# A change to a kernel

A Trainium2 kernel in Tile for eight cores. Each change is traced through the code before it is run; then its result is given, and at the end why.

## The inputs

From the reference program:

~~~python
kernel_name = 'mk_xattn_ffn_d1_seqx_r4_8b2873'
~~~

The reference program's inputs, by name, type and shape, before any split over the cores:

~~~text
x: bfloat16 [32, 128, 256]
ctx_768: bfloat16 [32, 128, 192]
L0_xattn_Wq: bfloat16 [256, 256]
L0_xattn_bq: bfloat16 [256]
L0_xattn_Wk: bfloat16 [192, 256]
L0_xattn_bk: bfloat16 [256]
L0_xattn_Wv: bfloat16 [192, 256]
L0_xattn_bv: bfloat16 [256]
L0_xattn_Wo: bfloat16 [256, 256]
L0_xattn_bo: bfloat16 [256]
L0_ffn_clip_x: bfloat16 [1]
L0_ffn_clip_down: bfloat16 [1]
L0_ffn_w_gate: bfloat16 [704, 256]
L0_ffn_w_up: bfloat16 [704, 256]
L0_ffn_w_down: bfloat16 [256, 704]
~~~

## The kernel

This version passes the check below.

~~~python
import numpy as np
from concourse.libnrt import get_dma_mask_from_physical, logical_to_physical_core_id
import concourse.tile as tile
from concourse import bass, mybir
F32 = mybir.dt.float32
BF16 = mybir.dt.bfloat16
I8 = mybir.dt.int8
AF = mybir.ActivationFunctionType
OP = mybir.AluOpType
AX = mybir.AxisListType
ET = mybir.EngineType
GROUPS = [list(range(8))]
B, T, C, CK, H, D, I = 4, 128, 256, 192, 16, 16, 704
NT = B * T
IR = I // 8
HR = C // 8
ITILES = [(t, 128) for t in range(5)] + [(5, 64)]
MAGIC = 12582912.0
EPS = 1e-5
def input_shard_spec():
    ax = ("core_a", "core_b", "hbm")
    return {
        "x": (ax, None, None),
        "ctx_768": (ax, None, None),
        "L0_ffn_w_gate": (ax, None),
        "L0_ffn_w_up": (ax, None),
        "L0_ffn_w_down": (ax, None),
    }
def kernel(tc, ins, outs):
    nc = tc.nc
    out = outs[0]
    from contextlib import ExitStack
    V, A, P, PE = nc.vector, nc.scalar, nc.gpsimd, nc.tensor
    with ExitStack() as es:
        cst = es.enter_context(tc.sbuf_pool(name="cst", bufs=1))
        sb = es.enter_context(tc.sbuf_pool(name="sb", bufs=1))
        wk = es.enter_context(tc.sbuf_pool(name="wk", bufs=3))
        es.enter_context(tc.manual_schedule(engines={ET.PE, ET.Activation, ET.DVE, ET.Pool, ET.SP}))
        xt = [cst.tile([128, 2, C], BF16, name=f"xt{h}") for h in range(2)]
        ct = [cst.tile([128, 2, CK], BF16, name=f"ct{h}") for h in range(2)]
        wq = cst.tile([128, 2, C], BF16, name="wq")
        bq = cst.tile([1, C], BF16, name="bq")
        wk_ = cst.tile([97, 2, C], BF16, name="wk_")
        wv_ = cst.tile([97, 2, C], BF16, name="wv_")
        wo = cst.tile([128, 2, C], BF16, name="wo")
        bo = cst.tile([128, C], BF16, name="bo")
        clips = cst.tile([1, 2], BF16, name="clips")
        wgu = cst.tile([IR, 2, C], BF16, name="wgu")
        wd = cst.tile([HR, I], BF16, name="wd")
        V.memset(bo[:], 0.0)
        A.dma_start(out=ct[0][:], in_=ins["ctx_768"][0:2].rearrange("b q c -> q b c"))
        nc.sync.dma_start(out=xt[0][:], in_=ins["x"][0:2].rearrange("b q c -> q b c"))
        nc.sync.dma_start(out=xt[1][:], in_=ins["x"][2:4].rearrange("b q c -> q b c"))
        A.dma_start(out=wk_[0:96, :, :], in_=ins["L0_xattn_Wk"].rearrange("(t p) n -> p t n", p=96))
        nc.sync.dma_start(out=wk_[96:97, 1, :], in_=ins["L0_xattn_bk"][None, :])
        nc.sync.dma_start(out=wq[:], in_=ins["L0_xattn_Wq"].rearrange("(t p) n -> p t n", p=128))
        nc.sync.dma_start(out=bq[:], in_=ins["L0_xattn_bq"][None, :])
        nc.sync.dma_start(out=wv_[0:96, :, :], in_=ins["L0_xattn_Wv"].rearrange("(t p) n -> p t n", p=96))
        nc.sync.dma_start(out=wv_[96:97, 1, :], in_=ins["L0_xattn_bv"][None, :])
        nc.sync.dma_start(out=ct[1][:], in_=ins["ctx_768"][2:4].rearrange("b q c -> q b c"))
        nc.sync.dma_start(out=wo[:], in_=ins["L0_xattn_Wo"].rearrange("(t p) n -> p t n", p=128))
        nc.sync.dma_start(out=bo[0:1, :], in_=ins["L0_xattn_bo"][None, :])
        A.preload_act_table_set("natural_log_exp_and_others")
        ident = cst.tile([128, 128], BF16, name="ident")
        identf = cst.tile([128, 128], F32, name="identf")
        mask = cst.tile([128, 2], F32, name="mask")
        warm = cst.tile([128, 512], BF16, name="warm")
        eps_t = cst.tile([128, 1], F32, name="eps_t")
        ones_b = cst.tile([1, 256], BF16, name="ones_b")
        ones_k = cst.tile([128, 128], BF16, name="ones_k")
        cT = sb.tile([97, 2, NT], BF16, name="cT")
        Va = sb.tile([128, B, H, D + 1], BF16, name="Va")
        P.memset(ident[:], 0.0)
        P.affine_select(ident[:], ident[:], [[-1, 128]], OP.not_equal, 1.0, 0, 1)
        V.memset(warm[:], 0.0)
        V.memset(cT[96:97, :, :], 1.0)
        V.memset(eps_t[:], EPS)
        V.memset(ones_b[:], 1.0)
        P.memset(ones_k[:], 1.0)
        V.tensor_reduce(
            mask[:], ident[:].rearrange("p (g a e) -> p a g e", g=4, a=2), AX.XY, OP.add
        )
        P.memset(Va[:, :, :, D : D + 1], 1.0)
        P.dma_start(out=wgu[:, 0, :], in_=ins["L0_ffn_w_gate"][:, :])
        P.dma_start(out=wgu[:, 1, :], in_=ins["L0_ffn_w_up"][:, :])
        P.dma_start(out=wd[:], in_=ins["L0_ffn_w_down"][:, :])
        P.dma_start(out=clips[:, 0:1], in_=ins["L0_ffn_clip_x"][None, :])
        P.dma_start(out=clips[:, 1:2], in_=ins["L0_ffn_clip_down"][None, :])
        P.tensor_copy(identf[:], ident[:])
        xn = sb.tile([128, B, C], BF16, name="xn")
        xnT = sb.tile([128, 2, NT], BF16, name="xnT")
        QT = sb.tile([128, 2, NT], BF16, name="QT")
        Km = sb.tile([128, 2, 2, NT], BF16, name="Km")
        st1 = sb.tile([128, B, 6], F32, name="st1")
        mv1 = sb.tile([128, B, 2], F32, name="mv1")
        rs1 = sb.tile([128, B], F32, name="rs1")
        qb = sb.tile([128, 2], F32, name="qb")
        kraw = sb.tile([128, 2, 2 * T], BF16, name="kraw")
        def rstd_of(rs, mv):
            A.activation(rs, mv, AF.Ln, bias=eps_t[:])
            A.activation(rs, rs, AF.Exp, scale=-0.5)
        x1 = sb.tile([128, B, C], F32, name="x1")
        xn2 = sb.tile([128, B, C], F32, name="xn2")
        amx = sb.tile([128, B + 1], F32, name="amx")
        wdq = sb.tile([HR, I], BF16, name="wdq")
        msg = sb.tile([128, 4, IR], BF16, name="msg")
        msgd = sb.tile([128, 6, HR], BF16, name="msgd")
        ev = sb.tile([128, 4, 8, IR], BF16, name="ev")
        evd = sb.tile([128, 8, 6, HR], BF16, name="evd")
        P.memset(msgd[:], 0.0)
        krow = cst.tile([1, 2, 128], F32, name="krow")
        xq = sb.tile([128, 2, NT], BF16, name="xq")
        xq8 = sb.tile([128, 2, NT], I8, name="xq8")
        xTs = sb.tile([128, 2, 2 * T], F32, name="xTs")
        hT = sb.tile([128, 6, NT], BF16, name="hT")
        amh = sb.tile([128, 2, 6], F32, name="amh")
        V.memset(amh[:], 0.0)
        V.memset(hT[64:128, 5, :], 0.0)
        psA = es.enter_context(tc.psum_pool(name="psA", bufs=1))
        if True:
            def ps(shape, dt, name, tag, bufs):
                return psA.tile(shape, dt, name=name, tag=tag, bufs=bufs)
            misc = lambda shape, dt, name: ps(shape, dt, name, "misc", 1)
            def warm_up(n, w, cols=512):
                for _ in range(n):
                    PE.matmul(w[:, 0:cols], lhsT=warm[:, 0:128], rhs=warm[:, 0:cols], start=True, stop=True)
            def ctx_T(h):
                p = misc([96, 2, 2 * T], BF16, "cps")
                for bb in range(2):
                    for kt in range(2):
                        PE.transpose(p[:, kt, bb * T : (bb + 1) * T], ct[h][:, bb, kt * 96 : (kt + 1) * 96], ident[:])
                A.copy(cT[0:96, :, h * 256 : (h + 1) * 256], p[:])
            def k_mm(h, p, t):
                hs = slice(h * 256, (h + 1) * 256)
                cs = slice(t * 128, (t + 1) * 128)
                PE.matmul(p, lhsT=wk_[0:96, 0, cs], rhs=cT[0:96, 0, hs], start=True, stop=False)
                PE.matmul(p, lhsT=wk_[:, 1, cs], rhs=cT[:, 1, hs], start=False, stop=True)
            def k_evac(h, p, t, par, act):
                o = Km[:, t, par, h * 256 : (h + 1) * 256]
                if act:
                    A.activation(o, p, AF.Copy, scale=mask[:, par : par + 1])
                else:
                    V.tensor_scalar(o, p, mask[:, par : par + 1], None, OP.mult)
            def v_mm(h):
                p = misc([128, 2, C], F32, "vps")
                for bb in range(2):
                    ts = slice((2 * h + bb) * T, (2 * h + bb + 1) * T)
                    PE.matmul(p[:, bb, :], lhsT=cT[0:96, 0, ts], rhs=wv_[0:96, 0, :], start=True, stop=False)
                    PE.matmul(p[:, bb, :], lhsT=cT[:, 1, ts], rhs=wv_[:, 1, :], start=False, stop=True)
                A.copy(Va[:, 2 * h : 2 * h + 2, :, 0:D], p[:].rearrange("p b (h d) -> p b h d", d=D))
            def ln1_stats(h, bb):
                V.bn_stats(st1[:, 2 * h + bb, :], xt[h][:, bb, :])
                V.bn_aggr(mv1[:, 2 * h + bb, :], st1[:, 2 * h + bb, :])
            def ln1_rstd(h):
                rstd_of(rs1[:, 2 * h : 2 * h + 2], mv1[:, 2 * h : 2 * h + 2, 1])
            def x_T(h, p, kt):
                for bb in range(2):
                    PE.transpose(p[:, bb * T : (bb + 1) * T], xn[:, 2 * h + bb, kt * 128 : (kt + 1) * 128], ident[:])
            def q_bias():
                p = ps([128, 2], F32, "qbp", "ST", 3)
                for t in range(2):
                    PE.matmul(p[:, t : t + 1], lhsT=bq[:, t * 128 : (t + 1) * 128], rhs=ones_b[:, 0:1], start=True, stop=True)
                V.tensor_scalar(qb[:], p[:], 0.25, None, OP.mult)
            def q_mm(h, p, t):
                hs = slice(h * 256, (h + 1) * 256)
                cs = slice(t * 128, (t + 1) * 128)
                for kt in range(2):
                    PE.matmul(p, lhsT=wq[:, kt, cs], rhs=xnT[:, kt, hs], start=kt == 0, stop=kt == 1)
            U = {}
            def rows(u):
                b, r = divmod(u, 4)
                return slice(b * T, (b + 1) * T), slice(32 * r, 32 * r + 32)
            def scores(us, ut):
                mms = [[], []]
                for u in us:
                    U[u] = {"S": ps([128, 4, T], F32, "S", "S", 2)}
                for u in ut:
                    U[u]["ST"] = ps([128, 4, T], F32, "ST", "ST", 3)
                for t in range(2):
                    for u in us:
                        ts, rs_ = rows(u)
                        mms[t].append((U[u]["S"][:, 2 * t : 2 * t + 2, :], QT[rs_, t, ts], Km[rs_, t, :, ts], dict(start=True, stop=True)))
                    for j in (2 * t, 2 * t + 1):
                        for u in ut:
                            ts, rs_ = rows(u)
                            mms[t].append((
                                U[u]["ST"][:, j, :], Km[rs_, j // 2, j % 2, ts], QT[rs_, j // 2, ts],
                                dict(start=j == 0, stop=False, skip_group_check=True),
                            ))
                for o, l, r_, kw in mms[0] + mms[1]:
                    PE.matmul(o, lhsT=l, rhs=r_, **kw)
            def S_max(u):
                m = wk.tile([128, 4], BF16, name="m", bufs=4)
                V.tensor_reduce(m[:], U[u]["S"][:], AX.X, OP.max, negate=True)
                U[u]["m"] = m
            def m_mm(u):
                ST, m = U[u]["ST"], U[u]["m"]
                for j in range(4):
                    PE.matmul(
                        ST[:, j, :], lhsT=m[:, j : j + 1].to_broadcast([128, 128]), rhs=ident[:],
                        start=False, stop=True, skip_group_check=True,
                    )
            def exp(u):
                PT = wk.tile([128, 4, T], BF16, name="PT", bufs=4)
                A.activation(PT[:], U[u]["ST"][:], AF.Exp)
                U[u]["PT"] = PT
            O, X = {}, {}
            def PV(u):
                b, r = divmod(u, 4)
                if r == 0:
                    O[b] = ps([128, H, D + 1], F32, "O", "O", 2)
                for j in range(4):
                    h = 8 * (j // 2) + 2 * r + (j % 2)
                    PE.matmul(O[b][:, h, :], lhsT=U[u]["PT"][:, j, :], rhs=Va[:, b, h, :], start=True, stop=True)
            def c1_rec(b):
                rec = wk.tile([128, H, 1], F32, name="rec")
                V.reciprocal(rec[:], O[b][:, :, D : D + 1])
                X.setdefault(b, {})["rec"] = rec
            def c1_mul(b):
                On = wk.tile([128, H, D], BF16, name="On")
                V.tensor_tensor(On[:], O[b][:, :, 0:D], X[b]["rec"][:].to_broadcast([128, H, D]), OP.mult)
                X[b]["On"] = On
            def c2(b):
                p = ps([128, 2, T], BF16, "oT_ps", *(("misc", 1) if b < 2 else ("O", 2)))
                oT = wk.tile([128, 2, T], BF16, name="oT")
                On = X[b]["On"][:].rearrange("p h d -> p (h d)")
                for t in range(2):
                    PE.transpose(p[:, t, :], On[:, t * 128 : (t + 1) * 128], ident[:])
                A.copy(oT[:], p[:])
                X[b]["oT"] = oT
            def c3a(b):
                xp = ps([128, C], F32, "xp", *(("misc", 1) if b < 2 else ("S", 2)))
                PE.matmul(xp[:], lhsT=ident[:], rhs=xt[b // 2][:, b % 2, :], start=True, stop=False)
                PE.matmul(xp[:], lhsT=ones_k[:], rhs=bo[:], start=False, stop=False)
                X.setdefault(b, {})["xp"] = xp
            def c3b(b):
                for t in range(2):
                    PE.matmul(X[b]["xp"][:], lhsT=X[b]["oT"][:, t, :], rhs=wo[:, t, :], start=False, stop=t == 1)
            def c4_stats(b):
                X[b]["st"] = wk.tile([128, 6], F32, name="st2")
                V.bn_stats(X[b]["st"][:], x1[:, b, :] if b == 0 else X[b]["xp"][:])
            def c4_aggr(b):
                X[b]["mv"] = wk.tile([128, 2], F32, name="mv2")
                V.bn_aggr(X[b]["mv"][:], X[b]["st"][:])
            def c4_copy(b):
                A.copy(x1[:, b, :], X[b]["xp"][:])
            def c4_rstd(b):
                rs2 = wk.tile([128, 1], F32, name="rs2")
                rstd_of(rs2[:], X[b]["mv"][:, 1:2])
                X[b]["rs"] = rs2
            def c4_nb(b):
                nb2 = wk.tile([128, 1], F32, name="nb2")
                P.tensor_scalar(nb2[:], X[b]["mv"][:, 0:1], -1.0, X[b]["rs"][:], OP.mult, OP.mult)
                X[b]["nb"] = nb2
            def c4_xn2(b):
                P.tensor_scalar(xn2[:, b, :], x1[:, b, :], X[b]["rs"][:], X[b]["nb"][:], OP.mult, OP.add)
            def c4_max(b):
                V.tensor_reduce(amx[:, b : b + 1], xn2[:, b, :], AX.X, OP.max, apply_absolute_value=True)
            W = {}
            am = wk.tile([IR, 3], F32, name="am_w", bufs=1)
            sc = wk.tile([IR, 3], F32, name="sc_w", bufs=1)
            inv = wk.tile([IR, 3], F32, name="inv_w", bufs=1)
            V.memset(am[:], 1.0)
            def w_absmax_gu():
                V.tensor_reduce(am[:, 0:2], wgu[:], AX.X, OP.max, apply_absolute_value=True)
            def w_absmax_d():
                V.tensor_reduce(am[0:HR, 2:3], wd[:], AX.X, OP.max, apply_absolute_value=True)
            def w_scale(c):
                V.tensor_scalar(sc[:, c], am[:, c], 1.0 / 127.0, None, OP.mult)
            def w_inv(c):
                V.reciprocal(inv[:, c], sc[:, c])
            GU, DN = slice(0, 2), slice(2, 3)
            gq = sb.tile([IR, 2, C], BF16, name="gq")
            def w_quant():
                for g in range(2):
                    tmp = wk.tile([IR, C], F32, name="tmp_gu", bufs=2)
                    P.tensor_scalar(tmp[:], wgu[:, g, :], inv[:, g : g + 1], MAGIC, OP.mult, OP.add)
                    P.tensor_scalar(gq[:, g, :], tmp[:], -MAGIC, sc[:, g : g + 1], OP.add, OP.mult)
            def w_quant_d():
                tmp = wk.tile([HR, I], F32, name="tmp_d", bufs=1)
                P.tensor_scalar(tmp[:], wd[:], inv[0:HR, 2:3], MAGIC, OP.mult, OP.add)
                P.tensor_scalar(wdq[:], tmp[:], -MAGIC, sc[0:HR, 2:3], OP.add, OP.mult)
            def w_T():
                p = misc([128, 4, IR], BF16, "wps")
                for g in range(2):
                    for kt in range(2):
                        PE.transpose(p[:, 2 * g + kt, :], gq[:, g, kt * 128 : (kt + 1) * 128], ident[0:IR, 0:IR])
                A.copy(msg[:], p[:])
            def w_Td():
                p = misc([128, 6, HR], BF16, "wpd")
                for t, n in ITILES:
                    PE.transpose(p[0:n, t, :], wdq[:, t * 128 : t * 128 + n], ident[0:HR, 0:HR])
                A.copy(msgd[:, 0:5, :], p[:, 0:5, :])
                A.copy(msgd[0:64, 5, :], p[0:64, 5, :])
            def w_send():
                with tc.collective(replica_groups=GROUPS, shared_outs=[ev[:], evd[:]], sems=2) as cc:
                    r0, r1 = cc.sems
                    inc = cc.remote_dma_broadcast_einops(ev[:], msg[:], remote_sem=r0, repeat="R p g f -> S p g R f")
                    incd = cc.remote_dma_broadcast_einops(evd[:], msgd[:], remote_sem=r1, repeat="R p t f -> S p R t f")
                    cc.wait_inc(r0, inc, acquire=[ev[:]])
                    cc.wait_inc(r1, incd, acquire=[evd[:]])
            def bn1(b):
                V.bn_stats(st1[:, b, :], xt[b // 2][:, b % 2, :])
            def ag1(b):
                V.bn_aggr(mv1[:, b, :], st1[:, b, :])
            def xn1(b):
                V.tensor_scalar(xn[:, b, :], xt[b // 2][:, b % 2, :], mv1[:, b, 0:1], rs1[:, b : b + 1], OP.subtract, OP.mult)
            wps = ps([128, 512], F32, "warmp", "ST", 3)
            warm_up(6, wps)
            cp = [ps([96, 2 * T], BF16, "cps", "O", 2) for _ in range(2)]
            for kt in range(2):
                for bb in range(2):
                    PE.transpose(cp[kt][:, bb * T : (bb + 1) * T], ct[0][:, bb, kt * 96 : (kt + 1) * 96], ident[:])
            warm_up(1, wps)
            ln1_stats(0, 0)
            ln1_stats(0, 1)
            ln1_rstd(0)
            bn1(2)
            A.copy(cT[0:96, 0, 0:256], cp[0][:])
            V.tensor_copy(cT[0:96, 1, 0:256], cp[1][:])
            xn1(0)
            xn1(1)
            bn1(3)
            kp = [ps([128, 2 * T], F32, "kps", "S", 2) for _ in range(2)]
            k_mm(0, kp[0][:], 0)
            xp_ = [ps([128, 2 * T], BF16, "xps", "O", 2) for _ in range(2)]
            x_T(0, xp_[0], 0)
            x_T(0, xp_[1], 1)
            k_mm(0, kp[1][:], 1)
            k_evac(0, kp[0][:], 0, 0, True)
            V.tensor_copy(xnT[:, 0, 0:256], xp_[0][:])
            q_bias()
            A.copy(xnT[:, 1, 0:256], xp_[1][:])
            k_evac(0, kp[0][:], 0, 1, True)
            k_evac(0, kp[1][:], 1, 0, False)
            ag1(2)
            ag1(3)
            k_evac(0, kp[1][:], 1, 1, False)
            qp = [ps([128, 2 * T], F32, "qps", "O", 2), ps([128, 2 * T], F32, "qps2", "O", 2)]
            for t in range(2):
                q_mm(0, qp[t][:], t)
            A.activation(QT[:, 0, 0:256], qp[0][:], AF.Identity, bias=qb[:, 0:1], scale=0.25)
            V.tensor_scalar(QT[:, 1, 0:256], qp[1][:], 0.25, qb[:, 1:2], OP.mult, OP.add)
            ln1_rstd(1)
            xn1(2)
            xn1(3)
            v_mm(0)
            kinv = cst.tile([1, 2], F32, name="kinv")
            def k0():
                A.activation(kinv[:], clips[:], AF.Exp, scale=-1.0)
            def k1():
                V.tensor_scalar(kinv[:], kinv[:], 127.0, 127.0, OP.mult, OP.add)
            def k2():
                V.reciprocal(kinv[:], kinv[:])
            def k3():
                V.tensor_copy(krow[:], kinv[:].unsqueeze(2).to_broadcast([1, 2, 128]))
            def run(tab, u):
                for f, *args in tab.get(u, []):
                    f(*args)
            def k_half1():
                p = ps([128, 2, 2 * T], F32, "kps1", "O", 2)
                for t in range(2):
                    k_mm(1, p[:, t, :], t)
                A.copy(kraw[:], p[:])
            def k_mask(b):
                for par in range(2):
                    ts, hs = slice(b * T, (b + 1) * T), slice((b - 2) * T, (b - 1) * T)
                    P.tensor_scalar(Km[:, :, par, ts], kraw[:, :, hs], mask[:, par : par + 1], None, OP.mult)
            def x_half1():
                p = ps([128, 2, 2 * T], BF16, "xps1", "O", 2)
                for kt in range(2):
                    x_T(1, p[:, kt, :], kt)
                A.copy(xnT[:, :, 256:512], p[:])
            def q_half1():
                p = misc([128, 2, 2 * T], F32, "qps1")
                for t in range(2):
                    q_mm(1, p[:, t, :], t)
                for t in range(2):
                    A.activation(QT[:, t, 256:512], p[:, t, :], AF.Identity, bias=qb[:, t : t + 1], scale=0.25)
            EARLY = {0: [(ctx_T, 1), (x_half1,)]}
            MID = {1: [(w_inv, DN), (w_quant_d,), (k_mask, 2)], 2: [(w_scale, GU)]}
            LATE = {
                0: [(q_half1,), (k_half1,), (w_absmax_d,), (w_scale, DN)],
                1: [(v_mm, 1), (w_absmax_gu,)],
                2: [(w_inv, GU), (w_quant,), (k_mask, 3), (w_Td,), (k0,)],
                3: [(c1_rec, 0), (c1_mul, 0), (w_T,), (w_send,)],
                4: [(k1,), (c2, 0)],
                5: [(c1_rec, 1), (k2,), (c1_mul, 1), (c3a, 0), (c3b, 0), (c4_copy, 0)],
                6: [(k3,), (c2, 1)],
                7: [(c1_rec, 2), (c4_stats, 0), (c1_mul, 2), (c4_aggr, 0), (c3a, 1), (c3b, 1), (c4_rstd, 0), (c4_nb, 0), (c4_xn2, 0)],
            }
            scores((0, 1), (0, 1))
            for p in range(8):
                a_, b_ = 2 * p, 2 * p + 1
                S_max(a_)
                run(MID, p)
                S_max(b_)
                run(EARLY, p)
                scores((a_ + 2, b_ + 2) if p < 7 else (), (a_, b_) if p else ())
                m_mm(a_)
                exp(a_)
                m_mm(b_)
                exp(b_)
                if p:
                    PV(a_ - 2)
                    PV(a_ - 1)
                run(LATE, p)
            xT = [ps([128, 2, 2 * T], F32, "xT", "ST", 3) for _ in range(2)]
            def xn2_T(b):
                for t in range(2):
                    PE.transpose(xT[b // 2][:, t, (b % 2) * T : (b % 2 + 1) * T], xn2[:, b, t * 128 : (t + 1) * 128], identf[:])
            def c4_xn2_act(b):
                A.activation(xn2[:, b, :], X[b]["xp"][:], AF.Identity, bias=X[b]["nb"][:], scale=X[b]["rs"][:])
            wps = ps([128, 512], F32, "warmp", "ST", 3)
            PV(14)
            c3a(2)
            c2(2)
            PV(15)
            c1_rec(3)
            c4_stats(1)
            c3a(3)
            c4_copy(1)
            c3b(2)
            c1_mul(3)
            c4_aggr(1)
            c2(3)
            c4_rstd(1)
            xn2_T(0)
            c4_stats(2)
            warm_up(1, wps)
            c4_max(0)
            c4_aggr(2)
            c3b(3)
            c4_nb(1)
            c4_xn2(1)
            c4_rstd(2)
            warm_up(3, wps)
            c4_nb(2)
            c4_stats(3)
            c4_xn2_act(2)
            xn2_T(1)
            mm = wk.tile([128, 2], F32, name="mm", bufs=1)
            c4_aggr(3)
            c4_rstd(3)
            c4_nb(3)
            V.tensor_reduce(mm[:, 0:1], X[3]["xp"][:], AX.X, OP.max)
            c4_max(1)
            V.tensor_reduce(mm[:, 1:2], X[3]["xp"][:], AX.X, OP.min)
            c4_max(2)
            V.tensor_scalar(amx[:, 3:5], mm[:], X[3]["mv"][:, 0:1], X[3]["rs"][:], OP.subtract, OP.mult)
            xn2_T(2)
            c4_copy(2)
            warm_up(5, wps)
        def max_send(am, nm, behind):
            mine = cst.tile([1, 1], F32, name="mine" + nm)
            every = cst.tile([1, 8], F32, name="every" + nm)
            a1 = cst.tile([128, 1], F32, name="a1" + nm)
            V.tensor_reduce(a1[:], am, AX.X, OP.max, apply_absolute_value=True)
            behind()
            p1 = ps([1, 128], F32, "p1", "O", 2)
            PE.transpose(p1[:], a1[:], identf[:])
            V.tensor_reduce(mine[:], p1[:], AX.X, OP.max)
            with tc.collective(replica_groups=GROUPS, shared_outs=[every[:]], sems=1) as cc:
                (recv,) = cc.sems
                inc = cc.remote_dma_broadcast_einops(every[:], mine[:], remote_sem=recv, repeat="R p f -> S p (R f)")
                cc.wait_inc(recv, inc, acquire=[every[:]])
            return every
        def max_scale(every, k, nm):
            p2 = ps([128, 8], F32, "p2", "O", 2)
            PE.matmul(p2[:], lhsT=k, rhs=every[:], start=True, stop=True)
            s = cst.tile([128, 1], F32, name="s" + nm)
            inv = cst.tile([128, 1], F32, name="inv" + nm)
            V.tensor_reduce(s[:], p2[:], AX.X, OP.max)
            V.reciprocal(inv[:], s[:])
            return s, inv
        def behind_x():
            c4_xn2_act(3)
            A.copy(xTs[:], xT[0][:])
            c4_copy(3)
            A.preload_act_table(AF.Silu)
        everyx = max_send(amx[:], "x", behind_x)
        xn2_T(3)
        warm_up(1, wps)
        sx, invx = max_scale(everyx, krow[:, 0, :], "x")
        warm_up(4, wps)
        V.tensor_scalar(xq8[:, :, 0:256], xTs[:], invx[:], None, OP.mult)
        V.tensor_copy(xq[:, :, 0:256], xq8[:, :, 0:256])
        A.activation(xq8[:, :, 256:512], xT[1][:], AF.Copy, scale=invx[:])
        A.copy(xq[:, :, 256:512], xq8[:, :, 256:512])
        hmin = wk.tile([128, NT], BF16, name="hmin", bufs=1)
        if True:
            def h_min(t, n):
                V.tensor_scalar(hmin[0:n, :], hT[0:n, t, :], 1.0, None, OP.mult, OP.min, accum_out=amh[0:n, 1, t : t + 1])
            for t, n in ITILES:
                G = ps([128, NT], F32, "G", *(("S", 2) if t < 3 else ("ST", 3) if t < 5 else ("S", 2)))
                Up = ps([128, NT], F32, "Up", *(("O", 2) if t % 3 < 2 else ("misc", 1)))
                isl = slice(t * 128, t * 128 + n)
                for g, Pt in ((0, G), (1, Up)):
                    for hs in (slice(0, 256), slice(256, 512)) if t == 0 else (slice(0, 512),):
                        for kt in range(2):
                            PE.matmul(
                                Pt[0:n, hs], lhsT=ev[:, 2 * g + kt, :, :].rearrange("p r f -> p (r f)")[:, isl],
                                rhs=xq[:, kt, hs], start=kt == 0, stop=kt == 1,
                            )
                sg = wk.tile([128, NT], F32, name="sg")
                A.activation(sg[0:n, :], G[0:n, :], AF.Silu, scale=sx[0:n, :])
                V.tensor_tensor_reduce(
                    hT[0:n, t, :], Up[0:n, :], sg[0:n, :], sx[0:n, :], -3.0e38, OP.mult, OP.max, accum_out=amh[0:n, 0, t : t + 1]
                )
                if t:
                    h_min(t - 1, 128)
            h_min(5, 64)
        ot = sb.tile([128, B, C], BF16, name="ot")
        every = sb.tile([128, 8, B, C], BF16, name="every")
        hq8 = sb.tile([128, 6, NT], I8, name="hq8")
        hq = sb.tile([128, 6, NT], BF16, name="hq")
        if True:
            wps = ps([128, 512], F32, "warmp", "S", 2)
            warm_up(7, wps)
            everyh = max_send(amh[:].rearrange("p a t -> p (a t)"), "h", lambda: None)
            warm_up(3, wps)
            sh, invh = max_scale(everyh, krow[:, 1, :], "h")
            warm_up(6, wps)
            yps = []
            for b in range(B):
                ts = slice(b * T, (b + 1) * T)
                V.tensor_scalar(hq8[:, :, ts], hT[:, :, ts], invh[:], None, OP.mult)
                A.copy(hq[:, 0:4, ts], hq8[:, 0:4, ts])
                P.tensor_copy(hq[:, 4:6, ts], hq8[:, 4:6, ts])
                yp = ps([128, C], F32, "yp", *(("O", 2) if b < 2 else ("misc", 1) if b == 2 else ("ST", 3)))
                for t, n in ITILES:
                    PE.matmul(yp[:], lhsT=hq[0:n, t, ts], rhs=evd[0:n, :, t, :], start=t == 0, stop=t == 5)
                yps.append(yp)
            for b in range(B):
                V.scalar_tensor_tensor(ot[:, b, :], yps[b][:], sh[:], x1[:, b, :], OP.mult, OP.add)
            out_b = out.rearrange("(r b) q c -> b q r c", b=B)
            with tc.collective(replica_groups=GROUPS, shared_outs=[every[:]], sems=B) as cc:
                for arm in tc.SwitchCoreId([ET.Pool, ET.SP, ET.Activation], n=128):
                    r = arm.logical % 8
                    phys = [logical_to_physical_core_id(arm.logical - r + k, arm.node_id_4) for k in range(8)]
                    masks = [get_dma_mask_from_physical(p, phys[0]) for p in phys]
                    if r == 0:
                        cc.wait_entry_barrier(synchronizes=[])
                    for b in range(B):
                        if r:
                            cc.remote_dma(
                                every[:, r, b, :], ot[:, b, :], remote_sem=cc.sems[b],
                                pid=phys[0] % 8, routing_id=arm.pa.rid, dma_engine_mask=masks[r],
                            )
                        else:
                            inc = sum(bin(m).count("1") for m in masks[1:])
                            cc.wait_inc(cc.sems[b], inc, acquire=[every[:, :, b, :]])
                            A.dma_start(out=out[b], in_=ot[:, b, :])
                            nc.sync.dma_start(out=out_b[b][:, 1:8, :], in_=every[:, 1:8, b, :])
~~~

## The check

Each version is built for the chip and then run in the instruction-level simulator with its race detector on. The run must end, and the outputs must be finite and agree with the reference within bounds. A version can fail by a data race, a semaphore race, a deadlock, NaN or inf, wrong values, a read of memory that it has not written, or a refusal by the build. The simulator fills memory that was never written with NaN and refuses most reads of bytes that still belong to an earlier tile. Tile gives a tile its slot at its first write; tiles of one tag take their slots in the order in which the code first writes them, while other ready work may be reordered; a deadlock over slots is found when the kernel is built.

## Change 1, to the kernel above

~~~diff
--- before.py
+++ after.py
@@ -17,6 +17,7 @@
 ITILES = [(t, 128) for t in range(5)] + [(5, 64)]
 MAGIC = 12582912.0
 EPS = 1e-5
+CLAMP = 10000.0
 def input_shard_spec():
     ax = ("core_a", "core_b", "hbm")
     return {
@@ -167,6 +168,7 @@
                 for kt in range(2):
                     PE.matmul(p, lhsT=wq[:, kt, cs], rhs=xnT[:, kt, hs], start=kt == 0, stop=kt == 1)
             U = {}
+            mall = sb.tile([128, 16, 4], BF16, name="mall")
             def rows(u):
                 b, r = divmod(u, 4)
                 return slice(b * T, (b + 1) * T), slice(32 * r, 32 * r + 32)
@@ -190,8 +192,8 @@
                 for o, l, r_, kw in mms[0] + mms[1]:
                     PE.matmul(o, lhsT=l, rhs=r_, **kw)
             def S_max(u):
-                m = wk.tile([128, 4], BF16, name="m", bufs=4)
-                V.tensor_reduce(m[:], U[u]["S"][:], AX.X, OP.max, negate=True)
+                m = mall[:, u, :]
+                V.tensor_reduce(m, U[u]["S"][:], AX.X, OP.max, negate=True)
                 U[u]["m"] = m
             def m_mm(u):
                 ST, m = U[u]["ST"], U[u]["m"]
@@ -377,6 +379,71 @@
                     q_mm(1, p[:, t, :], t)
                 for t in range(2):
                     A.activation(QT[:, t, 256:512], p[:, t, :], AF.Identity, bias=qb[:, t : t + 1], scale=0.25)
+            flag = cst.tile([1, 1], F32, name="flag")
+            mabs = cst.tile([128, 1], F32, name="mabs")
+            def clip_max():
+                V.tensor_reduce(mabs[:], mall[:].rearrange("p u j -> p (u j)"), AX.X, OP.max, apply_absolute_value=True)
+            def clip_T():
+                X["clip"] = misc([1, 128], F32, "mabs_T")
+                PE.transpose(X["clip"][:], mabs[:], identf[:])
+            def clip_flag():
+                V.tensor_reduce(flag[:], X["clip"][:], AX.X, OP.max)
+            def clip_attention():
+                bits = nc.values_load(
+                    flag[:].bitcast(mybir.dt.int32), engines=[ET.PE, ET.Activation, ET.DVE, ET.Pool, ET.SP],
+                    skip_runtime_bounds_check_because="any value is fine, it is only compared",
+                )
+                with tc.If(bits > int(np.float32(CLAMP - 144.0).view(np.int32))):
+                    for b in range(B):
+                        Ob = ps([128, H, D + 1], F32, "Oc", "O", 2)
+                        for r in range(4):
+                            ts, rs_ = rows(4 * b + r)
+                            S = misc([128, 4, T], F32, "Sc")
+                            for t in range(2):
+                                PE.matmul(S[:, 2 * t : 2 * t + 2, :], lhsT=QT[rs_, t, ts], rhs=Km[rs_, t, :, ts], start=True, stop=True)
+                            Sc = wk.tile([128, 4, T], F32, name="Sc_s", bufs=1)
+                            V.tensor_scalar(Sc[:], S[:], CLAMP, -CLAMP, OP.min, OP.max)
+                            m = wk.tile([128, 4], F32, name="m_c", bufs=1)
+                            V.tensor_reduce(m[:], Sc[:], AX.X, OP.max, negate=True)
+                            Pc = wk.tile([128, 4, T], BF16, name="Pc", bufs=1)
+                            for j in range(4):
+                                A.activation(Pc[:, j, :], Sc[:, j, :], AF.Exp, bias=m[:, j : j + 1])
+                            pT = misc([128, 4, T], BF16, "pT")
+                            for j in range(4):
+                                PE.transpose(pT[:, j, :], Pc[:, j, :], ident[:])
+                            PT = wk.tile([128, 4, T], BF16, name="PTc", bufs=1)
+                            A.copy(PT[:], pT[:])
+                            for j in range(4):
+                                h = 8 * (j // 2) + 2 * r + (j % 2)
+                                PE.matmul(Ob[:, h, :], lhsT=PT[:, j, :], rhs=Va[:, b, h, :], start=True, stop=True)
+                        rec = wk.tile([128, H, 1], F32, name="rec_c", bufs=1)
+                        V.reciprocal(rec[:], Ob[:, :, D : D + 1])
+                        On = wk.tile([128, H, D], BF16, name="On_c", bufs=1)
+                        V.tensor_tensor(On[:], Ob[:, :, 0:D], rec[:].to_broadcast([128, H, D]), OP.mult)
+                        p = misc([128, 2, T], BF16, "oTc")
+                        for t in range(2):
+                            PE.transpose(p[:, t, :], On[:].rearrange("p h d -> p (h d)")[:, t * 128 : (t + 1) * 128], ident[:])
+                        oT = wk.tile([128, 2, T], BF16, name="oT_c", bufs=1)
+                        A.copy(oT[:], p[:])
+                        xp = X[3]["xp"] if b == 3 else misc([128, C], F32, "xpc")
+                        PE.matmul(xp[:], lhsT=ident[:], rhs=xt[b // 2][:, b % 2, :], start=True, stop=False)
+                        PE.matmul(xp[:], lhsT=ones_k[:], rhs=bo[:], start=False, stop=False)
+                        for t in range(2):
+                            PE.matmul(xp[:], lhsT=oT[:, t, :], rhs=wo[:, t, :], start=False, stop=t == 1)
+                        st = wk.tile([128, 6], F32, name="st_c", bufs=1)
+                        V.bn_stats(st[:], xp[:])
+                        mv = wk.tile([128, 2], F32, name="mv_c", bufs=1)
+                        V.bn_aggr(mv[:], st[:])
+                        rs = X[3]["rs"] if b == 3 else wk.tile([128, 1], F32, name="rs_c", bufs=1)
+                        rstd_of(rs[:], mv[:, 1:2])
+                        V.tensor_scalar(xn2[:, b, :], xp[:], mv[:, 0:1], rs[:], OP.subtract, OP.mult)
+                        V.tensor_reduce(amx[:, b : b + 1], xn2[:, b, :], AX.X, OP.max, apply_absolute_value=True)
+                        if b < 3:
+                            A.copy(x1[:, b, :], xp[:])
+                            xn2_T(b)
+                        else:
+                            V.tensor_copy(amx[:, 4:5], amx[:, 3:4])
+                            V.tensor_scalar(X[3]["nb"][:], mv[:, 0:1], -1.0, rs[:], OP.mult, OP.mult)
             EARLY = {0: [(ctx_T, 1), (x_half1,)]}
             MID = {1: [(w_inv, DN), (w_quant_d,), (k_mask, 2)], 2: [(w_scale, GU)]}
             LATE = {
@@ -423,13 +490,16 @@
             c3b(2)
             c1_mul(3)
             c4_aggr(1)
+            clip_max()
             c2(3)
             c4_rstd(1)
             xn2_T(0)
+            clip_T()
             c4_stats(2)
             warm_up(1, wps)
             c4_max(0)
             c4_aggr(2)
+            clip_flag()
             c3b(3)
             c4_nb(1)
             c4_xn2(1)
@@ -450,7 +520,8 @@
             V.tensor_scalar(amx[:, 3:5], mm[:], X[3]["mv"][:, 0:1], X[3]["rs"][:], OP.subtract, OP.mult)
             xn2_T(2)
             c4_copy(2)
-            warm_up(5, wps)
+            warm_up(1, wps)
+            clip_attention()
         def max_send(am, nm, behind):
             mine = cst.tile([1, 1], F32, name="mine" + nm)
             every = cst.tile([1, 8], F32, name="every" + nm)
@@ -480,7 +551,7 @@
             A.preload_act_table(AF.Silu)
         everyx = max_send(amx[:], "x", behind_x)
         xn2_T(3)
-        warm_up(1, wps)
+        warm_up(4, wps)
         sx, invx = max_scale(everyx, krow[:, 0, :], "x")
         warm_up(4, wps)
         V.tensor_scalar(xq8[:, :, 0:256], xTs[:], invx[:], None, OP.mult)
~~~

### Trace

1. Hunks in order.
 - The constant `CLAMP = 10000.0`.
 - `mall`, [128,16,4] BF16 in pool `sb`, 128 bytes per partition.
 - `S_max` writes `mall[:, u, :]` in place of the four-slot tile `m`.
 - `flag`, `mabs` and four functions: PSUM tags `misc` and `O`, new one-slot `wk` tiles, and possible rewrites of `xn2`, `x1`, `amx`, `xT`, `X[3]["xp"]`, `X[3]["rs"]`, `X[3]["nb"]`.
 - Calls of `clip_max`, `clip_T` and `clip_flag` in the tail.
 - `warm_up(5, wps)` becomes `warm_up(1, wps)` plus `clip_attention()`.
 - The warm-up after `xn2_T(3)` goes from 1 to 4.

2. Is `m` still readable by `m_mm`? `U[u]["m"]` is now the slice `mall[:, u, :]`, shape [128,4]; `m[:, j : j + 1].to_broadcast([128, 128])` takes a column exactly as before. Trip p=0 writes u=0,1; p=4 writes u=8,9; p=7 writes u=14,15. Sixteen distinct groups of 8 bytes, none rewritten, so the old wait on slot reuse goes with nothing left to protect. The output dtype stays BF16 and the operation is still a max.

3. Does `clip_max` read unwritten bytes of `mall`? It reads all 64 columns. The loop ran `S_max(a_)` and `S_max(b_)` for all p in 0..7 beforehand, so u=0..15 are all written. The writes are DVE and so is the read; a same-engine read after write needs a semaphore per the Trainium skill's VectorE page, but Tile generates one from the access. No gap.

4. `clip_T` takes the `misc` slot, of which there is one. Who holds it? For b<2 the `xp` tiles are `misc`; the last is `X[1]["xp"]`, from LATE[7] `(c3a, 1), (c3b, 1)`. Its readers are `c4_stats(1)` on DVE and `c4_copy(1)` on ScalarE. `c4_xn2(1)` reads `x1`, not `xp`. In the tail both readers come before `clip_max()`, while `c2(2)`, `c2(3)` use `O` and `c3a(2)`, `c3a(3)` use `S`. So PE at `clip_T` waits for ScalarE's `c4_copy(1)`.

5. Could that wait close a cycle? ScalarE order in the tail: copy of c2(2), `c4_copy(1)`, copy of c2(3), `c4_rstd(1)`. The copy of c2(2) needs PE transposes issued earlier than `clip_T`. DVE order before `clip_max`: `c1_rec(3)`, `c4_stats(1)`, `c1_mul(3)`, `c4_aggr(1)`, needing PV(15) and earlier PE work. Everything PE waits for depends on PE instructions in front of it: no cycle. Afterwards `clip_flag` on DVE stands after `c4_stats(2)`, `c4_max(0)`, `c4_aggr(2)`; `c4_stats(2)` needs `c3b(2)`, and `c4_max(0)` needs `c4_xn2(0)` on Pool. `c3b(3)`, behind `clip_T` on PE, is needed only by `c4_stats(3)`, later on DVE.

6. Operands of the detection. `PE.transpose(X["clip"][:], mabs[:], identf[:])`: F32 [128,1] to F32 PSUM [1,128], the shape of `p1`. `identf` is written once by Pool. `flag` is [1,1] F32 in SBUF, written by DVE from PSUM. `X["clip"]` is a string key beside integer keys and nothing iterates over `X`. All legal.

7. `values_load` reads `flag` bitcast to int32. The float is an absolute value, hence non-negative, and such floats order like their bit patterns; 9856.0 is the threshold. The skip argument removes a bounds check. No line writes `flag` again, so five engines read a stable word. Handling of `tc.If` and of that keyword inside the manual schedule is not visible in these lines.

8. Is the body legal at build even if the branch is not taken? `Sc` is 4·128·4 = 2048 bytes, one bank; `pT` 1024; `oTc` 512; `xpc` 1024; `Oc` 16·17·4 = 1088. All within one bank. BF16 transposes write BF16 tiles, F32 ones F32. `V.tensor_scalar(Sc[:], S[:], CLAMP, -CLAMP, ...)` has one PSUM input. Pool is given nothing in PSUM.

9. Slots inside the body, b=0: `Oc` takes an `O` slot; the last two `O` tiles were the `oT_ps` ones, read by `A.copy`. r=0: `Sc` takes `misc` (previous `mabs_T`, read by `clip_flag`), DVE reads it, then `pT` takes it after PE waits for DVE and ScalarE; `A.copy` frees it. r=1 to r=3 repeat. Then `oTc`, then `xpc`, each freed by its ScalarE or DVE reader before PE's next first write. For b=1 `Sc` waits for b=0's readers of `xpc`: `V.bn_stats`, `V.tensor_scalar`, `A.copy(x1...)`. PE's `xn2_T(0)` in between needs only DVE's `xn2`. At b=3 `xp` is `X[3]["xp"]`, still live in `S`. No cycle.

10. PSUM row tiles: the `Sc` matmuls run from partitions 32r, and r+1 uses the same `misc` bank. Could two row tiles write it at once? Between them stand the DVE read and the `pT` phase with its `A.copy`, so the slot waits separate them. In one `Sc`, t=0 and t=1 share the row tile, and t=1's `start=True` clears only bits while neither group has more to add.

11. Names used: `xn2_T` and `xT` are bound in the enclosing function before `clip_attention()` is called. `xT[1]` was first written by `xn2_T(2)`, outside the conditional, so no slot begins inside it that is read after.

12. State after the If. If skipped, `amx`, `xn2`, `x1`, `X[3]` hold the old path's values. If taken, b<3 rewrites `x1`, `xn2`, `amx`, `xT`; b=3 rewrites `X[3]["xp"]`, `rs`, `nb`, and `amx` columns 3 and 4; `behind_x` then recomputes `xn2[:, 3]` and `x1[:, 3]` from them. Consistent either way. No collective is inside, so cores may branch differently.

13. Is skipping correct? Every row maximum then lies within about ±9856; a score clamped at −10000 has its exponential at zero relative to such a maximum. BF16 rounding near 9856 moves by at most 32, under the 144 margin.

14. Space: about 5.3 KiB is added in `wk` and 128 bytes in `sb`; the largest tile is `every` at 16 KiB, and the listed tiles come nowhere near 208 KiB. The warm-ups write `wps`, the third `ST` tile; `G` takes `ST` only from t=3 on, after the last of them.

15. Weighing. Nothing traced fails. The riskiest new access is `clip_T`'s write into the single `misc` bank, closed by `c4_copy(1)` and `c4_stats(1)` standing before it. The remaining doubt is the builder's treatment of the conditional: slots released inside it and registers on five engines. The forecast is a pass.

Verdict before the run: it passes the check (chance of passing: 75 in 100).

### Result

The version passed the check.

## Why change 1 passed

A near version deadlocked:

~~~text
concourse.bass_interp.DeadlockException: Deadlock detected!
Tile mabs_T_703 (needed by I-704, InstMatmult from kernel.py::387) is waiting for a slot of tag 'misc' of pool 'psA' (bufs=1); all of that tag's slots are held by xp_671.
If the tiles on a line above must be live at the same time, raise bufs= for their tag or give some of them another tag.
Core 0, ins I-705, InstTensorReduce from kernel.py::388 deadlocked waiting for instruction I-704, InstMatmult from kernel.py::387 to complete in instruction I-705
Core 0, ins I-707, InstReciprocal from kernel.py::219 deadlocked waiting for instruction I-705, InstTensorReduce from kernel.py::388 to start in instruction I-707
[cut]
~~~

From that version to this one:

~~~diff
--- before.py
+++ after.py
@@ -381,10 +381,12 @@
                     A.activation(QT[:, t, 256:512], p[:, t, :], AF.Identity, bias=qb[:, t : t + 1], scale=0.25)
             flag = cst.tile([1, 1], F32, name="flag")
+            mabs = cst.tile([128, 1], F32, name="mabs")
+            def clip_max():
+                V.tensor_reduce(mabs[:], mall[:].rearrange("p u j -> p (u j)"), AX.X, OP.max, apply_absolute_value=True)
+            def clip_T():
+                X["clip"] = misc([1, 128], F32, "mabs_T")
+                PE.transpose(X["clip"][:], mabs[:], identf[:])
             def clip_flag():
-                a = cst.tile([128, 1], F32, name="mabs")
-                V.tensor_reduce(a[:], mall[:].rearrange("p u j -> p (u j)"), AX.X, OP.max, apply_absolute_value=True)
-                p = misc([1, 128], F32, "mabs_T")
-                PE.transpose(p[:], a[:], identf[:])
-                V.tensor_reduce(flag[:], p[:], AX.X, OP.max)
+                V.tensor_reduce(flag[:], X["clip"][:], AX.X, OP.max)
             def clip_attention():
                 bits = nc.values_load(
@@ -482,5 +484,4 @@
             c2(2)
             PV(15)
-            clip_flag()
             c1_rec(3)
             c4_stats(1)
@@ -490,11 +491,14 @@
             c1_mul(3)
             c4_aggr(1)
+            clip_max()
             c2(3)
             c4_rstd(1)
             xn2_T(0)
+            clip_T()
             c4_stats(2)
             warm_up(1, wps)
             c4_max(0)
             c4_aggr(2)
+            clip_flag()
             c3b(3)
             c4_nb(1)
~~~

The place most easily broken is the single `misc` slot. When `clip_T` wants it for `mabs_T`, the holder is `X[1]["xp"]`, from LATE[7]'s `(c3a, 1)`. It is read by `c4_stats(1)` on VectorE and by `c4_copy(1)` on ScalarE, so the transpose cannot start until both have run.

In the near version one function did everything, and it was called right after `PV(15)`, in front of `c1_rec(3)` and `c4_stats(1)`. The message says `mabs_T_703` waits for the slot held by `xp_671`, and the reduce I-705 waits for the transpose I-704. The holder's reader `c4_stats(1)` stood behind that reduce in VectorE's order. I-707, an `InstReciprocal` and likely `c1_rec(3)`, waits for I-705 to start. So the slot could never be released.

This version splits the function. `clip_max()` comes after `c4_stats(1)` and `c4_copy(1)`, then `clip_T()`, and `clip_flag()` only after `c4_aggr(2)`. Both readers of `xp` thus precede VectorE's wait for the transpose. That a tag with bufs=1 blocks its next tile until the holder is released comes from the message; the engine orders come from the code. The near version gives no program for a chip.

The trace in hindsight. Steps 4 and 5 decided it: they name the holder of `misc`, its two readers, and the VectorE order that the near version's deadlock confirms.

Step 5 is false in "needed only by `c4_stats(3)`": `c3b(3)` completes `X[3]["xp"]`, which the max and min reduces into `mm`, `c4_xn2_act(3)` and `c4_copy(3)` also read. All of these come after `clip_flag()`, so its conclusion stands.

Step 14 is false in "about 5.3 KiB is added in `wk`": the new tiles sum to 2048+16+1024+1024+64+512+512+24+8+4 = 5236 bytes, 5.1 KiB.

The pass settles the doubt of steps 7 and 15 that the build accepts the conditional. Whether the check's inputs take the branch is not shown.

To carry over. When a new tile joins a one-slot PSUM tag, find the tile that holds the slot, and check that its readers stand, on each engine, before any instruction that waits for the new tile's writer.
